# A change to a kernel

A Trainium2 kernel in raw Bass. Each change is traced through the code before it is run; then its result is given, and at the end why.

## The inputs

From the reference program:

~~~python
kernel_name = 'mk_hybrid_d2_jaxref_r8_23c462'
~~~

The reference program's inputs, by name, type and shape:

~~~text
L0_attn_a_x: float32 [8, 512, 128]
L0_attn_a_Wq: float32 [128, 64]
L0_attn_a_Wk: float32 [128, 64]
L0_attn_a_Wv: float32 [128, 128]
L0_attn_a_Wgk1: float32 [128, 16]
L0_attn_a_Wgk2: float32 [16, 64]
L0_attn_a_bgk2: float32 [64]
L0_attn_a_Wg: float32 [128, 128]
L0_attn_a_gnw: float32 [8]
L0_attn_a_Wo: float32 [128, 128]
L0_attn_b_q_w: float32 [128, 128]
L0_attn_b_q_b: float32 [128]
L0_attn_b_k_w: float32 [128, 128]
L0_attn_b_k_b: float32 [128]
L0_attn_b_v_w: float32 [128, 128]
L0_attn_b_v_b: float32 [128]
L0_attn_b_out_w: float32 [128, 128]
L0_attn_b_out_b: float32 [128]
L0_attn_b_proj: float32 [32, 8]
L0_attn_b_gamma: float32 [128]
L0_attn_b_beta: float32 [128]
L0_ffn_W1: float32 [512, 128]
L0_ffn_W2: float32 [128, 512]
L0_ffn_ln_g: float32 [128]
L0_ffn_ln_b: float32 [128]
L0_ffn_router_W: float32 [64, 128]
L0_ffn_router_b: float32 [64]
L0_ffn_raw_U: float32 [64, 128]
L0_ffn_raw_V: float32 [64, 128]
L0_ffn_gamma: float32 [1, 1, 128]
L1_attn_a_Wq: float32 [256, 128]
L1_attn_a_Wk: float32 [256, 128]
L1_attn_a_Wv: float32 [1024, 128]
L1_attn_a_Wo: float32 [128, 1024]
L1_attn_b_norm_w: float32 [128]
L1_attn_b_in_proj_w: float32 [772, 128]
L1_attn_b_conv_w: float32 [512, 4]
L1_attn_b_conv_b: float32 [512]
L1_attn_b_dt_bias: float32 [4]
L1_attn_b_A_log: float32 [4]
L1_attn_b_D: float32 [4]
L1_attn_b_gnorm_w: float32 [256]
L1_attn_b_out_proj_w: float32 [128, 256]
L1_ffn_wq: float32 [128, 128]
L1_ffn_wk: float32 [128, 128]
L1_ffn_wv: float32 [128, 128]
L1_ffn_wo: float32 [128, 128]
L1_ffn_w_router: float32 [128, 8]
L1_ffn_wg: float32 [8, 128, 384]
L1_ffn_wu: float32 [8, 128, 384]
L1_ffn_wd: float32 [8, 384, 128]
L1_ffn_g1: float32 [128]
L1_ffn_g2: float32 [128]
~~~

## The kernel

This version passes the check below. Parts that the changes do not touch are left out, as marked.

~~~python
from contextlib import ExitStack
import concourse.bass as bass
from concourse import mybir
import numpy as np
F32 = mybir.dt.float32
BF16 = mybir.dt.bfloat16
ALU = mybir.AluOpType
ACT = mybir.ActivationFunctionType
AX = mybir.AxisListType.X
P = 128
SEQS, SEQ_LEN, DIM = 8, 512, 128
TILES = SEQ_LEN // P
# ... lines 13 to 16 left out
class Steps:
    def __init__(self, eng, sem, s, per):
        self.eng, self.sem, self.s, self.per, self.n = eng, sem, s, per, 0
    def __call__(self, ins):
        ins.then_inc(self.sem, 1)
        self.n += 1
        self.eng.wait_ge(self.sem, self.s * self.per + self.n)
    def end(self):
        assert self.n == self.per, (self.n, self.per)
# ... lines 26 to 32 left out
    row = lambda v: np.broadcast_to(v.reshape(1, -1), (P, v.size))
# ... lines 34 to 124 left out
    at, out, groups = 0, {}, {}
# ... lines 126 to 131 left out
        at = -(-at // RUN) * RUN
# ... lines 133 to 142 left out
class Norm:
    def __init__(self, nc, ctx, k, name, eps, rms=False):
        sb = lambda n, shape: ctx.enter_context(nc.sbuf_tensor(f"{name}_{n}", shape, F32))
        sem = lambda n: k.semaphore(ctx, f"{name}_{n}")
        self.nc, self.k, self.eps, self.rms = nc, k, eps, rms
        self.stats_, self.mean_var = sb("stats", [P, TILES, 6]), sb("mean_var", [P, TILES, 2])
        self.guess, self.rstd, self.tmp = (sb(n, [P, TILES]) for n in ("guess", "rstd", "tmp"))
        self.dve_step, self.act_step = sem("dve_step"), sem("act_step")
        self.var_ready, self.guess_ready, self.rows_ready = sem("var_ready"), sem("guess_ready"), sem("rows_ready")
    def stats(self, dve, s, rows):
        nc, per = self.nc, 7 if self.rms else 5
        self.step = Steps(dve, self.dve_step, s, per)
# ... lines 155 to 172 left out
    def scale(self, dve, s, out, rows):
        nc, step = self.nc, self.step
        dve.wait_ge(self.guess_ready, s + 1)
        step(refine_rsqrt(nc, step, self.rstd[:, :], self.mean_var[:, :, 1], self.eps, self.guess[:, :], self.tmp[:, :]))
        for t in range(TILES):
            if self.rms:
                last = nc.vector.tensor_scalar(out(t), rows(t), self.rstd[:, t:t + 1], None, ALU.mult)
            else:
                last = nc.vector.tensor_scalar(out(t), rows(t), self.mean_var[:, t, 0:1], self.rstd[:, t:t + 1],
                                               ALU.subtract, ALU.mult)
        last.then_inc(self.rows_ready, 1)
        step.end()
# ... lines 185 to 187 left out
        last = nc.tensor.transpose(bank[:, t * P:(t + 1) * P], r, ident)
    return last
class InputNorm:
    def __init__(self, nc, ctx, k, name, eps, second_eps=None, source=None, rms=False):
        sb = lambda n, shape: ctx.enter_context(nc.sbuf_tensor(f"{name}_{n}", shape, F32))
        sem = lambda n: k.semaphore(ctx, f"{name}_{n}")
        self.source, self.rms, self.steps_after = k.x if source is None else source, rms, {}
        self.nc, self.k, self.eps = nc, k, [eps] + [second_eps] * (second_eps is not None)
        self.rows = SEQS * TILES
        self.phases = slice(0, TILES), slice(TILES, self.rows)
        self.row_stats, self.mean_var = sb("stats", [P, self.rows, 6]), sb("mean_var", [P, self.rows, 2])
        self.var = sb("var", [P, self.rows])
        self.guess, self.tmp = sb("guess", [P, self.rows]), sb("tmp", [P, self.rows])
        self.rstd = [sb(f"rstd{n}", [P, self.rows]) for n in range(len(self.eps))]
        self.vector_step, self.scalar_step = sem("vector_step"), sem("scalar_step")
        self.var_ready, self.guess_ready = sem("var_ready"), sem("guess_ready")
        self.rows_ready = [sem(f"rows_ready{n}") for n in range(len(self.eps))]
    def statistics(self, dve, phase):
# ... lines 206 to 208 left out
        step, ready = self.step, phase * len(self.eps)
        rows = self.phases[phase]
        for at in range(rows.start, rows.stop, TILES):
# ... lines 212 to 218 left out
        rstd = [r[:, rows] for r in self.rstd]
# ... lines 220 to 235 left out
        self.steps_after[phase] = step.n
    def first_guesses(self, act, phase):
        nc, rows = self.nc, self.phases[phase]
# ... lines 239 to 244 left out
    def scale(self, s, out, n=0, signal=None):
        for t in range(TILES):
            row = bass.ds(s * TILES + t, 1)
            last = self.nc.vector.tensor_scalar(out(t), self.k.x[:, row, :], self.mean_var[:, row, 0], self.rstd[n][:, row],
                                                ALU.subtract, ALU.mult)
        last.then_inc(signal or self.rows_ready[n], 1)
def gla_stage(nc, k, n_stage):
    with ExitStack() as ctx:
        sb = lambda name, shape: ctx.enter_context(nc.sbuf_tensor("gla_" + name, shape, F32))
        sem = lambda name: k.semaphore(ctx, "gla_" + name)
        outer = InputNorm(nc, ctx, k, "gla_outer", 1e-5)
        xn, xT = sb("xn", [P, TILES, P]), sb("xT", [P, 512])
# ... lines 257 to 263 left out
        dve_step, act_step, gate_step, out_taken = (sem(n) for n in ("dve_step", "act_step", "gate_step", "out_taken"))
# ... lines 265 to 271 left out
        po, pg, pm, py = p_tile[0]
        pxT, pz = p_tile[1][0:2]
        w = k.w
        with nc.Block() as block:
            @block.sync
            def _(sp):
                k.load_later_parameters(sp)
# ... lines 279 to 320 left out
            def _(act):
# ... lines 322 to 330 left out
                def decays(s):
# ... lines 332 to 376 left out
                    transpose_tiles(nc, pe, pxT, lambda t: xn[:, t, :], w("ident")).then_inc(xnT_ready, 1)
# ... lines 378 to 420 left out
def ffn_stage(nc, k, n_stage):
    NB = 64
    LOG1P = log1p_series()
    with ExitStack() as ctx:
        sb = lambda name, shape: ctx.enter_context(nc.sbuf_tensor(f"ffn{n_stage}_{name}", shape, F32))
        sem = lambda name: k.semaphore(ctx, f"ffn{n_stage}_{name}")
        w = k.w
        outer = InputNorm(nc, ctx, k, f"ffn{n_stage}_outer", 1e-5, 1e-5)
        xin, xinT = sb("xin", [P, TILES, P]), sb("xinT", [P, 512])
# ... lines 430 to 437 left out
        chain_step, dve_step, act_step, out_taken = (sem(n) for n in ("chain_step", "dve_step", "act_step", "out_taken"))
# ... lines 439 to 444 left out
        pxT, pyT, pr, pz, ph0, ph1, plat, py = k.banks
# ... lines 446 to 450 left out
                def _(sp):
                    sp.wait_ge(k.zero_set, 1)
                    for rows in k.slot_rows[0]:
                        sp.dma_start(rows.rearrange("(t p) d -> p t d", p=P),
                                     k.zero[:, :].unsqueeze(1).broadcast_to([P, rows.shape[0] // P, P])).then_inc(k.slots_cleared, 16)
                @block.gpsimd
                def _(pool):
                    pool.wait_ge(k.expert_loaded, 16)
                    high, low = k.expert_parts[:, 0, :], k.expert_parts[:, 1, :]
                    runs = [slice(a, a + RUN) for a in range(0, high.shape[1], RUN)]
                    for n, run in enumerate(runs):
                        nc.gpsimd.tensor_copy(high[:, run], k.expert_whole[:, run]).then_inc(k.expert_high, 1)
                        pool.wait_ge(k.expert_high, n + 1)
                        nc.gpsimd.tensor_tensor(low[:, run], k.expert_whole[:, run], high[:, run], ALU.subtract).then_inc(k.expert_low, 1)
                    pool.wait_ge(k.expert_low, len(runs))
# ... lines 466 to 577 left out
                    transpose_tiles(nc, pe, pyT, lambda t: yn[:, t, :], w("ident")).then_inc(ynT_done, 1)
                    pe.wait_ge(outer.rows_ready[0], s + 1)
                    transpose_tiles(nc, pe, pxT, lambda t: xin[:, t, :], w("ident")).then_inc(xinT_done, 1)
# ... lines 581 to 598 left out
                    transpose_tiles(nc, pe, pz, lambda t: hz[:, t, :], w("ident")).then_inc(hzT_done, 1)
# ... lines 600 to 618 left out
def favor_stage(nc, k, n_stage):
# ... lines 620 to 624 left out
    with ExitStack() as ctx:
        sb = lambda name, shape: ctx.enter_context(nc.sbuf_tensor("favor_" + name, shape, F32))
        sem = lambda name: k.semaphore(ctx, "favor_" + name)
        w = k.w
        outer = InputNorm(nc, ctx, k, "favor_outer", 1e-5)
        post = Norm(nc, ctx, k, "favor_post", 1e-6)
        xn, xnT, xin = sb("xn", [P, TILES, P]), sb("xnT", [P, 512]), sb("xin", [P, TILES, P])
# ... lines 632 to 640 left out
        dve_step, set_up, pool_set_up, xin_ready = sem("dve_step"), sem("set_up"), sem("pool_set_up"), sem("xin_ready")
        xnT_done, xnT_ready, qk_done, v_done, v_ready, qk_ready = (
            sem(n) for n in ("xnT_done", "xnT_ready", "qk_done", "v_done", "v_ready", "qk_ready"))
# ... lines 644 to 647 left out
        p_sum, p_add, p_t = k.banks[0:2], k.banks[2], k.banks[3]
        p_feat = k.banks[4:8]
        p_qk, p_v = (p_add, p_t), p_add
        p_den, p_out = p_sum, p_sum[0]
        with nc.Block() as block:
            @block.gpsimd
            def _(pool):
                nc.gpsimd.memset(vals[:, :, :], 0.0).then_inc(pool_set_up, 1)
                pool.wait_ge(pool_set_up, 1)
                nc.gpsimd.memset(vals[:, :, VW + D:VW + D + 1], 1.0).then_inc(set_up, 1)
# ... lines 658 to 768 left out
            def _(pe):
# ... lines 770 to 774 left out
                    transpose_tiles(nc, pe, p_t, lambda t: xn[:, t, :], w("ident")).then_inc(xnT_done, 1)
# ... lines 776 to 801 left out
                def sequence(s, more):
                    def scores(c):
                        tokens = slice(c * P, (c + 1) * P)
# ... lines 805 to 824 left out
                    def sums(c):
                        tokens = slice(c * P, (c + 1) * P)
# ... lines 827 to 877 left out
def taylor_stage(nc, k, n_stage):
# ... lines 879 to 884 left out
    with ExitStack() as ctx:
        sb = lambda name, shape: ctx.enter_context(nc.sbuf_tensor("taylor_" + name, shape, F32))
        sem = lambda name: k.semaphore(ctx, "taylor_" + name)
        w = k.w
        outer = InputNorm(nc, ctx, k, "taylor_outer", 1e-5)
        xin, xinT = sb("xin", [P, TILES, P]), sb("xinT", [P, 512])
# ... lines 891 to 894 left out
        dve_step = sem("dve_step")
# ... lines 896 to 898 left out
        den_done, den_ready, sum_done, y_ready = sem("den_done"), sem("den_ready"), sem("sum_done"), sem("y_ready")
        out_done, out_taken = sem("out_done"), sem("out_taken")
        p_score, p_den, p_sum, p_out = k.banks[0:4], k.banks[4], k.banks[5:7], k.banks[7]
        def causal(b):
# ... lines 903 to 1001 left out
                        last = nc.tensor.transpose(p_score[t][:, 256:384], xin[:, t, :], w("ident"))
# ... lines 1003 to 1106 left out
def attention_stage(nc, k, n_stage):
# ... lines 1108 to 1120 left out
    with ExitStack() as ctx:
        sb = lambda name, shape, dt=F32: ctx.enter_context(nc.sbuf_tensor(f"attn{n_stage}_{name}", shape, dt))
        sem = lambda name: k.semaphore(ctx, f"attn{n_stage}_{name}")
        w = k.w
        outer = InputNorm(nc, ctx, k, f"attn{n_stage}_outer", 1e-5, 1e-6)
        ident = sb("ident", [P, P], BF16)
# ... lines 1127 to 1136 left out
        set_up, vals_cleared, dve_step, rec_step = sem("set_up"), sem("pool_set_up"), sem("dve_step"), sem("rec_step")
# ... lines 1138 to 1148 left out
        turned_done, norm_ready, back_done, back_ready, o_done, xin_ready, h_ready = (
# ... lines 1150 to 1155 left out
        front = lambda s: s < SEQS
        with nc.Block() as block:
# ... lines 1158 to 1160 left out
                nc.vector.tensor_copy(ident[:, :], w("ident")).then_inc(set_up, 1)
# ... lines 1162 to 1334 left out
            def _(act):
# ... lines 1336 to 1367 left out
                def take_normed(s):
# ... lines 1369 to 1371 left out
                    nc.scalar.copy(normedT[:, :], p_m[:, :]).then_inc(back_ready, 1)
# ... lines 1373 to 1458 left out
            def _(pe):
                k.await_parameters(pe, "moe")
                mm = nc.tensor.matmul
                pe.wait_ge(set_up, 1)
                def turn_rows(s):
# ... lines 1464 to 1468 left out
                    transpose_tiles(nc, pe, p_m, lambda t: xr[:, t, :], w("ident")).then_inc(xrT_done, 1)
# ... lines 1470 to 1572 left out
                def turn_sums(s, n):
# ... lines 1574 to 1583 left out
                    transpose_tiles(nc, pe, p_m, lambda t: attn[:, n, t * P:(t + 1) * P], w("ident")).then_inc(turned_done, 1)
                def turn_back(s):
# ... lines 1586 to 1588 left out
                    transpose_tiles(nc, pe, p_m, lambda t: normed[:, t, :], w("ident")).then_inc(back_done, 1)
# ... lines 1590 to 1650 left out
def expert_stage(nc, k, n_stage):
# ... lines 1652 to 1660 left out
    DEPTH, AHEAD = 6, 4
# ... lines 1662 to 1666 left out
    with ExitStack() as ctx:
        sb = lambda name, shape, dt=F32: ctx.enter_context(nc.sbuf_tensor(f"moe{n_stage}_{name}", shape, dt))
        sem = lambda name: k.semaphore(ctx, f"moe{n_stage}_{name}")
# ... lines 1670 to 1681 left out
        xin, parts = sb("xin", [P, DEPTH, P]), sb("parts", [P, 4, 2, P], BF16)
        gate, prod, prodT = (sb(n, [P, 2, HIDDEN]) for n in ("gate", "prod", "prodT"))
        result, picked = sb("result", [P, DEPTH, P]), sb("picked", [P, PICKS, PLACES, P])
        dve_step = sem("dve_step")
# ... lines 1686 to 1695 left out
        p_t, p_logits, p_count = k.banks[0:2], k.banks[2:5], k.banks[5]
        p_x, p_turned, p_up, p_down, p_gate = k.banks[0], k.banks[1], k.banks[2:4], k.banks[4], k.banks[6:8]
# ... lines 1698 to 1703 left out
        with nc.Block() as block:
            @block.sync
            def _(sp):
                def load(i):
                    if i in FIRST_TILE:
                        part = part_of_tile(i)
                        sp.wait_ge(sent[part], (used + 1) * PART_ROWS[part] * PICKS * 16)
                    if i >= DEPTH:
                        sp.wait_ge(turned, i - DEPTH + 1)
                    sp.dma_start(xin[:, i % DEPTH, :], tile_rows(rows_in, i)).then_inc(loaded[i % DEPTH], 16)
                def store(i):
                    sp.wait_ge(result_ready, i + 1)
                    sp.dma_start(tile_rows(rows_out, i), result[:, i % DEPTH, :]).then_inc(stored[i % DEPTH], 16)
                for i in range(-AHEAD, TOTAL):
                    if i + AHEAD < TOTAL:
                        load(i + AHEAD)
                    if i >= 2:
                        store(i - 2)
                store(TOTAL - 2)
                store(TOTAL - 1)
                for n in range(DEPTH):
                    sp.wait_ge(stored[n], last_store(len(PART_ROWS) - 1, n) * 16)
            @block.vector
            def _(dve):
                k.await_parameters(dve, "moe")
# ... lines 1729 to 1737 left out
                def route(part):
# ... lines 1739 to 1761 left out
                    nc.vector.tensor_tensor(e_top[:, rows, :], top[:, rows, :], top[:, rows, 0:1].broadcast_to([P, n_rows, 8]), ALU.subtract).then_inc(top_ready, 1)
# ... lines 1763 to 1788 left out
                    step(nc.vector.tensor_tensor_scan(flat(running_), w("ones")[:, 0:n_rows * EXPERTS], flat(count_), 0.0, ALU.mult, ALU.add))
# ... lines 1790 to 1798 left out
                    step(nc.vector.tensor_tensor_scan(ends[:, :], w("ones")[:, 0:EXPERTS], tiles[:, :], 0.0, ALU.mult, ALU.add))
# ... lines 1800 to 1841 left out
                def low(i):
                    dve.wait_ge(high_ready, i + 1)
                    nc.vector.scalar_tensor_tensor(parts[:, i % 4, 1, :], p_x[:, 0:P], w("attn_g2"), parts[:, i % 4, 0, :], ALU.mult,
                                                   ALU.subtract).then_inc(low_ready, 1)
# ... lines 1846 to 1881 left out
            def _(pool):
                for row in range(EARLY_SEQS * TILES):
                    if row == 0:
                        pool.wait_ge(norm.vector_step, norm.steps_after[0])
                    if row == TILES:
                        pool.wait_ge(norm.vector_step, norm.steps_after[1])
                    last = nc.gpsimd.tensor_scalar(hr[:, row, :], k.h[:, row, :], norm.rstd[0][:, row:row + 1], None, ALU.mult)
                    if row % TILES == TILES - 1:
                        last.then_inc(hr_ready, 1)
                pool.wait_ge(k.slots_cleared, 16 * len(PART_ROWS))
                for part in range(len(PART_ROWS)):
                    pool.wait_ge(slot_ready, part + 1)
                    pool.wait_ge(hr_ready, min(EARLY_SEQS, -(-FIRST_ROW[part + 1] // TILES)))
                    if FIRST_ROW[part + 1] > EARLY_SEQS * TILES:
                        pool.wait_ge(later_hr_ready, -(-FIRST_ROW[part + 1] // TILES) - EARLY_SEQS)
                    for row in range(FIRST_ROW[part], FIRST_ROW[part + 1]):
                        for n in range(PICKS):
                            at = bass.IndirectOffsetOnAxis(ap=slot[:, n, row:row + 1], axis=0)
                            nc.gpsimd.indirect_dma_start(out=rows_in[part][:, :], out_offset=at, in_=hr[:, row, :], in_offset=None).then_inc(sent[part], 16)
                for part in range(len(PART_ROWS)):
                    for n in range(DEPTH):
                        pool.wait_ge(stored[n], last_store(part, n) * 16)
                    for row in range(FIRST_ROW[part], FIRST_ROW[part + 1]):
                        if row >= PLACES:
                            pool.wait_ge(second_added, row - PLACES + 1)
                        for n in range(PICKS):
                            at = bass.IndirectOffsetOnAxis(ap=slot[:, n, row:row + 1], axis=0)
                            nc.gpsimd.indirect_dma_start(out=picked[:, n, row % PLACES, :], out_offset=None, in_=rows_out[part][:, :],
                                                         in_offset=at).then_inc(fetched[row % PLACES], 16)
            @block.scalar
            def _(act):
                k.await_parameters(act, "moe")
# ... lines 1914 to 1916 left out
                def exponentials(part):
                    rows = slice(FIRST_ROW[part], FIRST_ROW[part + 1])
                    act.wait_ge(top_ready, part + 1)
                    nc.scalar.activation(e_top[:, rows, :], e_top[:, rows, :], ACT.Exp).then_inc(e_ready, 1)
                for s in range(SEQS):
# ... lines 1922 to 1924 left out
                    nc.scalar.activation(hrT[:, s % 2, :], p_t[s % 2][:, :], ACT.Identity, scale=w("attn_g2"), bias=k.const(0.0)).then_inc(hrT_ready, 1)
                    if s == 0:
                        act.wait_ge(norm.vector_step, norm.steps_after[1])
# ... lines 1928 to 1934 left out
                def high(i):
                    act.wait_ge(turned, i + 1)
                    nc.scalar.activation(parts[:, i % 4, 0, :], p_x[:, 0:P], ACT.Identity, scale=w("attn_g2"), bias=k.const(0.0)).then_inc(high_ready, 1)
                def silu(i):
# ... lines 1939 to 1941 left out
                    nc.scalar.activation(gate[:, i % 2, :], p_gate[i % 2][:, 0:HIDDEN], ACT.Silu).then_inc(gate_ready, 1)
                def take_turned(i):
                    act.wait_ge(prod_turned, i + 1)
                    nc.scalar.copy(prodT[:, i % 2, :], p_turned[:, 0:HIDDEN]).then_inc(prodT_ready, 1)
# ... lines 1946 to 1955 left out
            def _(pe):
                k.await_parameters(pe, "moe")
                mm = nc.tensor.matmul
                def turn_rows(s):
# ... lines 1960 to 1965 left out
                    transpose_tiles(nc, pe, p_t[s % 2], lambda t: hr[:, s * TILES + t, :], w("ident")).then_inc(hrT_done, 1)
                def route_rows(s):
                    pe.wait_ge(hrT_ready, s + 1)
                    group = next(n for n, (_, last) in enumerate(GROUPS_OF) if s < last)
# ... lines 1970 to 1973 left out
                def count_rows(part):
# ... lines 1975 to 1978 left out
                    mm(p_count[:, 0:size], w("ones"), held_[:, 0:size], start=True, stop=True)
                    mm(p_count[:, P:P + size], w("causal"), held_[:, 0:size], start=True, stop=True).then_inc(counted, 1)
# ... lines 1981 to 1991 left out
                def turn_slots(i):
# ... lines 1993 to 1996 left out
                    nc.tensor.transpose(p_x[:, 0:P], xin[:, i % DEPTH, :], w("ident")).then_inc(turned, 1)
# ... lines 1998 to 2002 left out
                def up(i):
# ... lines 2004 to 2010 left out
                    up_product(p_gate[i % 2], i, owners[i]).then_inc(gate_done, 1)
# ... lines 2012 to 2022 left out
                def turn_product(i):
# ... lines 2024 to 2026 left out
                    for m in range(HT):
                        ins = nc.tensor.transpose(p_turned[:, m * P:(m + 1) * P], prod[:, i % 2, m * P:(m + 1) * P], w("ident"))
# ... lines 2029 to 2036 left out
                    if i >= 2:
                        down(i - 2)
                    if 1 <= i <= TOTAL:
                        turn_product(i - 1)
# ... lines 2041 to 2046 stand in the diff
        sem = lambda name: k.semaphore(ctx, "ssd_" + name)
        w = k.w
        outer = InputNorm(nc, ctx, k, "ssd_outer", 1e-5, 1e-5)
        gnorm = Norm(nc, ctx, k, "ssd_gnorm", 1e-5, rms=True)
        xin, xn, xnT = sb("xin", [P, TILES, P]), sb("xn", [P, TILES, P]), sb("xnT", [P, 512])
        padded, conv, chan = sb("padded", [P, 4, 515]), sb("conv", [P, 4, 512]), sb("chan", [P, 4, 512])
        zs = sb("zs", [P, TILES, INNER])
        a_rate = sb("a_rate", [P, H])
        raw, u, dt, da = (sb(n, [P, TILES, H]) for n in ("raw", "u", "dt", "da"))
        tok = sb("tok", [P, 2, 384])
        decays = sb("decays", [P, 2, 3 * H])
        after_da, seg = sb("after_da", [P, TILES, H, P]), sb("seg", [P, 2, H, P])
        cb, mix = sb("cb", [P, 2, P]), sb("mix", [P, 2, H, P])
        xdt, xdecay = sb("xdt", [P, 2, H, HD]), sb("xdecay", [P, 2, H, HD])
        state, faded = sb("state", [P, 2, H, HD]), sb("faded", [P, H, HD])
        y, skip, yn, ynT = sb("y", [P, TILES, INNER]), sb("skip", [P, 2, INNER]), sb("yn", [P, TILES, INNER]), sb("ynT", [P, 2, 512])
        dve_step, conv_step, dt_step, act_step, set_up = (sem(n) for n in ("dve_step", "conv_step", "dt_step", "act_step", "set_up"))
        xnT_done, xnT_ready, chan_done, padded_ready, conv_ready, chan_ready, z_done, zs_ready, dt_done, raw_ready, u_ready, da_ready = (
            sem(n) for n in ("xnT_done", "xnT_ready", "chan_done", "padded_ready", "conv_ready", "chan_ready", "z_done", "zs_ready",
                             "dt_done", "raw_ready", "u_ready", "da_ready"))
# ... lines 2067 to 2088 stand in the diff
                        step(nc.vector.scalar_tensor_tensor(dt[:, :, :], dt[:, :, :], LOG1P[n], u[:, :, :], ALU.add, ALU.mult))
                    step(nc.vector.scalar_tensor_tensor(dt[:, :, :], raw[:, :, :], 0.0, dt[:, :, :], ALU.max, ALU.add))
                    nc.vector.scalar_tensor_tensor(da[:, :, :], dt[:, :, :], -1.0, a_rate[:, :].unsqueeze(1).broadcast_to([P, TILES, H]),
                                                   ALU.mult, ALU.mult).then_inc(da_ready, 1)
                    step.end()
                def convolve(s, m):
                    step = Steps(dve, conv_step, s * 4 + m, 2)
                    dve.wait_ge(padded_ready, s * 4 + m + 1)
                    cw = w("ssd_conv_w")
                    for tap in range(3):
                        last = nc.vector.scalar_tensor_tensor(conv[:, m, :], padded[:, m, tap:tap + 512], cw[:, 4 * m + tap:4 * m + tap + 1],
                                                              conv[:, m, :], ALU.mult, ALU.add)
                        if tap < 2:
# ... lines 2102 to 2132 stand in the diff
                        if c < TILES - 1:
                            dve.wait_ge(add_done, s * (TILES - 1) + c + 1)
                            if c == 0:
                                nc.vector.tensor_copy(state[:, 1, :, :], add).then_inc(state_ready, 1)
                            else:
                                step(nc.vector.tensor_tensor(faded[:, :, :], state[:, b, :, :], per_head(decays[:, b, 2 * H:3 * H], HD), ALU.mult))
                                nc.vector.tensor_tensor(state[:, 1 - b, :, :], faded[:, :, :], add, ALU.add).then_inc(state_ready, 1)
                        yc = y[:, c, :]
                        yh = yc.rearrange("p (h d) -> p h d", d=HD)
                        if c > 0:
                            dve.wait_ge(off_done, s * (TILES - 1) + c)
                            off = p_off[:, 0:INNER].rearrange("p (h d) -> p h d", d=HD)
                            step(nc.vector.tensor_tensor(yh, off, per_head(decays[:, b, 0:H], HD), ALU.mult))
                            step(nc.vector.tensor_tensor(skip[:, b, :], skip[:, b, :], yc, ALU.add))
                        dve.wait_ge(diag_done, s * TILES + c + 1)
                        step(nc.vector.tensor_tensor(skip[:, b, :], p_diag[:, 0:INNER], skip[:, b, :], ALU.add))
                        dve.wait_ge(zs_ready, (s + 1) * 2)
                        nc.vector.tensor_tensor(yc, skip[:, b, :], zs[:, c, :], ALU.mult).then_inc(y_ready, 1)
# ... lines 2151 to 2183 stand in the diff
                nc.scalar.preload_act_table_set("natural_log_exp_and_others")
                act.wait_ge(set_up, 1)
                nc.scalar.activation(a_rate[:, :], w("ssd_a_log"), ACT.Exp).then_inc(set_up, 1)
                act.wait_ge(set_up, 2)
                outer.first_guesses(act, 0)
                def turn_rows(s):
                    act.wait_ge(xnT_done, s + 1)
                    nc.scalar.activation(xnT[:, :], p_xn[:, :], ACT.Identity, scale=w("ssd_norm_w"), bias=k.const(0.0)).then_inc(xnT_ready, 1)
                def channels(s, m):
                    act.wait_ge(chan_done, s * 4 + m + 1)
                    nc.scalar.copy(padded[:, m, 3:515], p_chan[:, :])
                    nc.scalar.activation(conv[:, m, :], p_chan[:, :], ACT.Identity, scale=w("ssd_conv_w")[:, 4 * m + 3:4 * m + 4],
                                         bias=w("ssd_conv_b")[:, m:m + 1]).then_inc(padded_ready, 1)
                def exp_of_time(s):
                    step = Steps(act, act_step, s, 1)
                    act.wait_ge(raw_ready, s + 1)
                    step(nc.scalar.activation(u[:, :, :], raw[:, :, :], ACT.Abs))
                    nc.scalar.activation(u[:, :, :], u[:, :, :], ACT.Exp, scale=-1.0).then_inc(u_ready, 1)
                    step.end()
                def silu_channels(s):
                    for m in range(4):
                        act.wait_ge(conv_ready, s * 4 + m + 1)
                        nc.scalar.activation(chan[:, m, :], conv[:, m, :], ACT.Silu).then_inc(chan_ready, 1)
                def silu_gates(s):
# ... lines 2208 to 2249 stand in the diff
            @block.tensor
            def _(pe):
                k.await_parameters(pe, "ssd")
                mm = nc.tensor.matmul
                def turn_rows(s):
                    pe.wait_ge(outer.rows_ready[1], s + 1)
                    transpose_tiles(nc, pe, p_xn, lambda t: xn[:, t, :], w("ident")).then_inc(xnT_done, 1)
                def channels(s, m):
# ... lines 2258 to 2261 left out
                    mm(p_chan[:, :], w("ssd_wx")[:, m * P:(m + 1) * P], xnT[:, :], start=True, stop=True).then_inc(chan_done, 1)
                def times_and_gates(s):
                    for t in range(TILES):
                        last = mm(p_dt[:, t * H:(t + 1) * H], xnT[:, t * P:(t + 1) * P], w("ssd_wdt"), start=True, stop=True)
                    last.then_inc(dt_done, 1)
                    pe.wait_ge(padded_ready, (s + 1) * 4)
                    for n in range(2):
# ... lines 2269 to 2303 stand in the diff
                            pe.wait_ge(state_ready, s * (TILES - 1) + c)
                            pe.wait_ge(y_ready, s * TILES + c)
                            mm(p_off[:, 0:INNER], chan[:, 3, tokens], state[:, c % 2, :, :], start=True, stop=True).then_inc(off_done, 1)
# ... lines 2307 to 2331 stand in the diff
                                      start=(n == 0), stop=(n == 1))
                    last.then_inc(out_done, 1)
                turn_rows(0)
# ... lines 2335 to 2340 stand in the diff
class Kit:
    FIRST = 128
    def __init__(self, nc):
        self.nc, self.semaphores = nc, []
# ... lines 2345 to 2351 left out
STAGE = {"gla": gla_stage, "ffn": ffn_stage, "favor": favor_stage, "taylor": taylor_stage, "ssd": ssd_stage}
CONSTS = (0.0, 1e-12, 1e-5, 1e-6, 1.0, -0.5 * float(np.log(32.0)), 4.0 / 32.0 ** 0.5)
def program(nc, x_dram, w_dram, out_dram, places, groups, width):
    k = Kit(nc)
    with ExitStack() as ctx:
# ... lines 2357 to 2360 left out
        k.psum = ctx.enter_context(nc.psum_tensor("bank", [P, 8, 512], F32))
        k.banks = [k.psum[:, n, :] for n in range(8)]
# ... lines 2363 to 2373 left out
        def w(name):
            at, rows, cols = places[name]
            group = next(g for g, (a, z) in groups.items() if a <= at < z)
            at -= groups[group][0]
            return held[group][0:rows, at:at + cols]
# ... lines 2379 to 2382 left out
        def await_parameters(eng, group):
            eng.wait_ge(loaded["common"], 16)
            eng.wait_ge(loaded[group], 16)
# ... lines 2386 to 2394 left out
        k.await_parameters = await_parameters
# ... lines 2396 to 2399 left out
        turn = next((n for n, name in enumerate(stages) if name not in EARLY), len(stages))
# ... lines 2401 to 2403 left out
        k.slot_rows = [[nc.dram_tensor(f"slot_rows_{n}{part}", (tiles * P, P), F32, kind="Internal").ap() for part, tiles in enumerate(PART_TILES)]
# ... lines 2405 to 2418 left out
        with nc.Block() as block:
            @block.sync
            def _(sp):
                sp.dma_start(k.x[:, 0:TILES, :], x_tiles[:, 0:TILES, :]).then_inc(k.x_loaded[0], 16)
                for g in FIRST_LOADED:
                    load(sp, g)
                sp.dma_start(k.x[:, TILES:, :], x_tiles[:, TILES:, :]).then_inc(k.x_loaded[1], 16)
            @block.vector
            def _(dve):
                nc.vector.memset(k.zero[:, :], 0.0).then_inc(k.zero_set, 1)
                for n, v in enumerate(CONSTS):
                    nc.vector.memset(consts[:, n:n + 1], v).then_inc(consts_set, 1)
                nc.vector.memset(k.spare[:, :], 0.0).then_inc(consts_set, 1)
                dve.wait_ge(consts_set, len(CONSTS) + 1)
# ... lines 2433 to 2451 left out
            def _(sp):
                for g in groups:
                    if g != SPLIT:
                        sp.wait_ge(loaded[g], 16)
                sp.dma_start(out_tiles, k.x[:, :, :]).then_inc(stored, 16)
                sp.wait_ge(stored, 16)
# ... lines 2458 to 2464 left out
    for name, (at, rows, cols) in places.items():
# ... lines 2466 to 2473 left out
~~~

## The check

Each version is built for the chip and then run in the instruction-level simulator with its race detector on. The run must end, and the outputs must be finite and agree with the reference within bounds. A version can fail by a data race, a semaphore race, a deadlock, NaN or inf, wrong values, a read of memory that it has not written, or a refusal by the build. The simulator fills memory that was never written with NaN and refuses most reads of bytes that still belong to an earlier tile.

## Change 1, to the kernel above

~~~diff
--- before.py
+++ after.py
@@ -2041,6 +2041,7 @@
         k.slot_uses += 1
 def ssd_stage(nc, k, n_stage):
     H, HD, INNER = 4, 64, 256
+    FRONT_STEPS = 4
     LOG1P = log1p_series()
     with ExitStack() as ctx:
         sb = lambda name, shape: ctx.enter_context(nc.sbuf_tensor("ssd_" + name, shape, F32))
@@ -2067,22 +2068,24 @@
         tok_done, tok_ready, sums_done, decays_ready, after_ready, seg_done, seg_ready, cb_done, mix_ready, xdt_ready, xdecay_ready = (
             sem(n) for n in ("tok_done", "tok_ready", "sums_done", "decays_ready", "after_ready", "seg_done", "seg_ready", "cb_done",
                              "mix_ready", "xdt_ready", "xdecay_ready"))
+        first_after_ready = sem("first_after_ready")
         off_done, add_done, diag_done, state_ready, y_ready, ynT_done, ynT_ready, out_done, out_taken, xin_ready = (
             sem(n) for n in ("off_done", "add_done", "diag_done", "state_ready", "y_ready", "ynT_done", "ynT_ready", "out_done", "out_taken", "xin_ready"))
-        p_t, p_seg, p_cb, p_diag, p_off, p_add, p_z, p_small = k.banks
-        p_xn, p_chan, p_dt, p_zs = p_z, p_z, p_cb, (p_add, p_z)
-        p_yn, p_out = (p_t, p_seg), p_diag
+        p_t, p_seg, p_cb, p_diag, p_states, p_gate, p_z, p_out = k.banks
+        p_small, p_off, p_add = p_cb[:, P:2 * P], p_states[:, 0:INNER], p_states[:, INNER:2 * INNER]
+        p_xn, p_chan, p_dt, p_zs, p_yn = p_z, p_z, p_cb, (p_gate, p_z), (p_gate, p_z)
         with nc.Block() as block:
             @block.vector
             def _(dve):
                 k.await_parameters(dve, "ssd")
                 nc.vector.memset(padded[:, :, 0:3], 0.0).then_inc(set_up, 1)
                 outer.statistics(dve, 0)
-                def steps_of_time(s):
-                    step = Steps(dve, dt_step, s, 11)
+                def raw_times(s):
                     dve.wait_ge(dt_done, s + 1)
                     nc.vector.tensor_tensor(raw[:, :, :], p_dt[:, 0:TILES * H].rearrange("p (t h) -> p t h", h=H),
                                             w("ssd_dt_bias").unsqueeze(1).broadcast_to([P, TILES, H]), ALU.add).then_inc(raw_ready, 1)
+                def steps_of_time(s):
+                    step = Steps(dve, dt_step, s, 11)
                     dve.wait_ge(u_ready, s + 1)
                     step(nc.vector.tensor_scalar(dt[:, :, :], u[:, :, :], LOG1P[9], None, ALU.mult))
                     for n in range(8, -1, -1):
@@ -2102,31 +2105,32 @@
                             step(last)
                     last.then_inc(conv_ready, 1)
                     step.end()
+                def decay_rows(s, c, signal):
+                    for h in range(H):
+                        last = nc.vector.tensor_scalar(after_da[:, c, h, :], w("after"), da[:, c, h:h + 1], None, ALU.mult)
+                    last.then_inc(signal, 1)
+                per_head = lambda ap, n: ap.unsqueeze(2).broadcast_to([P, H, n])
+                def front(s, c, step):
+                    b = c % 2
+                    dve.wait_ge(tok_ready, s * TILES + c + 1)
+                    inputs = tok[:, b, 0:INNER].rearrange("p (h d) -> p h d", d=HD)
+                    nc.vector.tensor_tensor(xdt[:, b, :, :], inputs, per_head(dt[:, c, :], HD), ALU.mult).then_inc(xdt_ready, 1)
+                    step(nc.vector.tensor_tensor(skip[:, b, :], tok[:, b, 0:INNER], w("ssd_d"), ALU.mult))
+                    dve.wait_ge(decays_ready, s * TILES + c + 1)
+                    dve.wait_ge(xdt_ready, s * TILES + c + 1)
+                    nc.vector.tensor_tensor(xdecay[:, b, :, :], xdt[:, b, :, :], per_head(decays[:, b, H:2 * H], HD), ALU.mult).then_inc(xdecay_ready, 1)
+                    dve.wait_ge(cb_done, s * TILES + c + 1)
+                    step(nc.vector.tensor_tensor(cb[:, b, :], p_cb[:, 0:P], w("causal"), ALU.mult))
+                    dve.wait_ge(seg_ready, s * TILES + c + 1)
+                    nc.vector.tensor_tensor(mix[:, b, :, :], seg[:, b, :, :], cb[:, b, :].unsqueeze(1).broadcast_to([P, H, P]), ALU.mult).then_inc(mix_ready, 1)
+                def prepare(s, step):
+                    steps_of_time(s)
+                    dve.wait_ge(da_ready, s + 1)
+                    decay_rows(s, 0, first_after_ready)
+                    front(s, 0, step)
                 def sequence(s, more):
                     step = Steps(dve, dve_step, s, 22)
-                    outer.scale(s, lambda t: xin[:, t, :], signal=xin_ready)
-                    if more:
-                        outer.scale(s + 1, lambda t: xn[:, t, :], 1)
-                    per_head = lambda ap, n: ap.unsqueeze(2).broadcast_to([P, H, n])
-                    def front(c):
-                        b = c % 2
-                        if c == 0:
-                            dve.wait_ge(da_ready, s + 1)
-                            for at in range(TILES):
-                                for h in range(H):
-                                    last = nc.vector.tensor_scalar(after_da[:, at, h, :], w("after"), da[:, at, h:h + 1], None, ALU.mult)
-                                last.then_inc(after_ready, 1)
-                        dve.wait_ge(tok_ready, s * TILES + c + 1)
-                        inputs = tok[:, b, 0:INNER].rearrange("p (h d) -> p h d", d=HD)
-                        nc.vector.tensor_tensor(xdt[:, b, :, :], inputs, per_head(dt[:, c, :], HD), ALU.mult).then_inc(xdt_ready, 1)
-                        step(nc.vector.tensor_tensor(skip[:, b, :], tok[:, b, 0:INNER], w("ssd_d"), ALU.mult))
-                        dve.wait_ge(decays_ready, s * TILES + c + 1)
-                        dve.wait_ge(xdt_ready, s * TILES + c + 1)
-                        nc.vector.tensor_tensor(xdecay[:, b, :, :], xdt[:, b, :, :], per_head(decays[:, b, H:2 * H], HD), ALU.mult).then_inc(xdecay_ready, 1)
-                        dve.wait_ge(cb_done, s * TILES + c + 1)
-                        step(nc.vector.tensor_tensor(cb[:, b, :], p_cb[:, 0:P], w("causal"), ALU.mult))
-                        dve.wait_ge(seg_ready, s * TILES + c + 1)
-                        nc.vector.tensor_tensor(mix[:, b, :, :], seg[:, b, :, :], cb[:, b, :].unsqueeze(1).broadcast_to([P, H, P]), ALU.mult).then_inc(mix_ready, 1)
+                    step.n = FRONT_STEPS
                     def back(c):
                         b = c % 2
                         add = p_add[:, 0:INNER].rearrange("p (h d) -> p h d", d=HD)
@@ -2151,33 +2155,61 @@
                         if c < TILES - 1:
                             dve.wait_ge(state_ready, s * (TILES - 1) + c + 1)
                         dve.wait_ge(y_ready, s * TILES + c + 1)
-                    front(0)
                     for c in range(TILES):
-                        if c + 1 < TILES:
-                            front(c + 1)
+                        if 0 < c < TILES - 1:
+                            front(s, c + 1, step)
                         back(c)
                         if more:
+                            if c == TILES - 1:
+                                raw_times(s + 1)
                             convolve(s + 1, c)
+                    if more:
+                        prepare(s + 1, step)
                     gnorm.stats(dve, s, lambda t: y[:, t, :])
                     gnorm.scale(dve, s, lambda t: yn[:, t, :], lambda t: y[:, t, :])
                     if more:
-                        steps_of_time(s + 1)
+                        front(s + 1, 1, step)
                     xs = k.x[:, bass.ds(s * TILES, TILES), :]
                     dve.wait_ge(xin_ready, s + 1)
                     step(nc.vector.tensor_tensor(xs, xs, xin[:, :, :], ALU.add))
                     dve.wait_ge(out_done, s + 1)
                     step(nc.vector.tensor_tensor(xs, xs, p_out[:, :].rearrange("p (t d) -> p t d", d=P), ALU.add))
                     carry_wait(nc, k.spare).then_inc(out_taken, 1)
-                    step.end()
-                outer.scale(0, lambda t: xn[:, t, :], 1)
                 outer.statistics(dve, 1)
                 for m in range(4):
                     convolve(0, m)
-                steps_of_time(0)
                 carry_wait(nc, k.spare).then_inc(out_taken, 1)
+                raw_times(0)
+                step = Steps(dve, dve_step, 0, FRONT_STEPS)
+                prepare(0, step)
+                front(0, 1, step)
+                step.end()
                 with dve.Fori(0, SEQS - 1) as s:
                     sequence(s, True)
                 sequence(SEQS - 1, False)
+            @block.gpsimd
+            def _(pool):
+                k.await_parameters(pool, "ssd")
+                def rows(s, out, n, signal):
+                    for t in range(TILES):
+                        row = s * TILES + t
+                        last = nc.gpsimd.tensor_scalar(out[:, t, :], k.x[:, row, :], outer.mean_var[:, row, 0:1], outer.rstd[n][:, row:row + 1],
+                                                       ALU.subtract, ALU.mult)
+                    last.then_inc(signal, 1)
+                pool.wait_ge(outer.vector_step, outer.steps_after[0])
+                rows(0, xn, 1, outer.rows_ready[1])
+                pool.wait_ge(outer.vector_step, outer.steps_after[1])
+                for s in range(SEQS):
+                    pool.wait_ge(da_ready, s + 1)
+                    for c in range(1, TILES):
+                        for h in range(H):
+                            last = nc.gpsimd.tensor_scalar(after_da[:, c, h, :], w("after"), da[:, c, h:h + 1], None, ALU.mult)
+                        last.then_inc(after_ready, 1)
+                    if s + 1 < SEQS:
+                        pool.wait_ge(xnT_done, s + 1)
+                        rows(s + 1, xn, 1, outer.rows_ready[1])
+                    pool.wait_ge(out_taken, s + 1)
+                    rows(s, xin, 0, xin_ready)
             @block.scalar
             def _(act):
                 k.await_parameters(act, "ssd")
@@ -2208,42 +2240,47 @@
                     for n in range(2):
                         act.wait_ge(z_done, s * 2 + n + 1)
                         nc.scalar.activation(zs[:, 2 * n:2 * n + 2, :], p_zs[n][:, :].rearrange("p (t d) -> p t d", d=INNER), ACT.Silu).then_inc(zs_ready, 1)
+                def chunk(s, c):
+                    b = c % 2
+                    if c >= 2:
+                        act.wait_ge(y_ready, s * TILES + c - 1)
+                    act.wait_ge(tok_done, s * TILES + c + 1)
+                    nc.scalar.copy(tok[:, b, :], p_t[:, 0:384]).then_inc(tok_ready, 1)
+                    act.wait_ge(sums_done, s * TILES + c + 1)
+                    nc.scalar.activation(decays[:, b, :], p_small[:, 0:3 * H], ACT.Exp).then_inc(decays_ready, 1)
+                    act.wait_ge(seg_done, s * TILES + c + 1)
+                    nc.scalar.activation(seg[:, b, :, :], p_seg[:, :].rearrange("p (h i) -> p h i", i=P), ACT.Exp).then_inc(seg_ready, 1)
+                def prepare(s):
+                    exp_of_time(s)
+                    silu_channels(s)
+                    silu_gates(s)
+                    nc.scalar.preload_act_table_set("natural_log_exp_and_others")
+                    chunk(s, 0)
                 def sequence(s, more):
-                    nc.scalar.preload_act_table_set("natural_log_exp_and_others")
                     if more:
                         turn_rows(s + 1)
-                    for c in range(TILES):
-                        b = c % 2
-                        if c >= 2:
-                            act.wait_ge(y_ready, s * TILES + c - 1)
-                        act.wait_ge(tok_done, s * TILES + c + 1)
-                        nc.scalar.copy(tok[:, b, :], p_t[:, 0:384]).then_inc(tok_ready, 1)
-                        act.wait_ge(sums_done, s * TILES + c + 1)
-                        nc.scalar.activation(decays[:, b, :], p_small[:, 0:3 * H], ACT.Exp).then_inc(decays_ready, 1)
-                        act.wait_ge(seg_done, s * TILES + c + 1)
-                        nc.scalar.activation(seg[:, b, :, :], p_seg[:, :].rearrange("p (h i) -> p h i", i=P), ACT.Exp).then_inc(seg_ready, 1)
-                        if more and c > 0:
+                    for c in range(1, TILES):
+                        if c > 1:
+                            chunk(s, c)
+                        if more:
                             channels(s + 1, c - 1)
                     if more:
                         channels(s + 1, TILES - 1)
+                        act.wait_ge(y_ready, (s + 1) * TILES)
+                        prepare(s + 1)
                     gnorm.first_guess(act, s)
-                    if more:
-                        exp_of_time(s + 1)
                     for n in range(2):
                         act.wait_ge(ynT_done, s * 2 + n + 1)
                         nc.scalar.activation(ynT[:, n, :], p_yn[n][:, :], ACT.Identity, scale=w("ssd_gnorm_w")[:, n:n + 1],
                                              bias=k.const(0.0)).then_inc(ynT_ready, 1)
                     if more:
-                        act.wait_ge(y_ready, (s + 1) * TILES)
-                        silu_channels(s + 1)
-                        silu_gates(s + 1)
+                        chunk(s + 1, 1)
                 turn_rows(0)
                 outer.first_guesses(act, 1)
                 for m in range(4):
                     channels(0, m)
-                exp_of_time(0)
-                silu_channels(0)
-                silu_gates(0)
+                prepare(0)
+                chunk(0, 1)
                 with act.Fori(0, SEQS - 1) as s:
                     sequence(s, True)
                 sequence(SEQS - 1, False)
@@ -2269,35 +2306,38 @@
                         for t in (2 * n, 2 * n + 1):
                             last = mm(p_zs[n][:, t % 2 * INNER:(t % 2 + 1) * INNER], xnT[:, t * P:(t + 1) * P], w("ssd_wz"), start=True, stop=True)
                         last.then_inc(z_done, 1)
+                def front(s, c):
+                    tokens = slice(c * P, (c + 1) * P)
+                    if c == 0:
+                        pe.wait_ge(da_ready, s + 1)
+                    else:
+                        pe.wait_ge(decays_ready, s * TILES + c)
+                    for n, name in enumerate(("causal", "after", "ones")):
+                        last = mm(p_small[:, n * H:(n + 1) * H], w(name), da[:, c, :], start=True, stop=True)
+                    last.then_inc(sums_done, 1)
+                    if c == 0:
+                        pe.wait_ge(chan_ready, (s + 1) * 4)
+                    else:
+                        pe.wait_ge(tok_ready, s * TILES + c)
+                    for m in range(3):
+                        last = nc.tensor.transpose(p_t[:, m * P:(m + 1) * P], chan[:, m, tokens], w("ident"))
+                    last.then_inc(tok_done, 1)
+                    if c > 0:
+                        pe.wait_ge(mix_ready, s * TILES + c)
+                    mm(p_cb[:, 0:P], chan[:, 2, tokens], chan[:, 3, tokens], start=True, stop=True).then_inc(cb_done, 1)
+                    if c == 0:
+                        pe.wait_ge(first_after_ready, s + 1)
+                    else:
+                        pe.wait_ge(after_ready, s * (TILES - 1) + c)
+                    if c > 0:
+                        pe.wait_ge(seg_ready, s * TILES + c)
+                    for h in range(H):
+                        last = mm(p_seg[:, h * P:(h + 1) * P], after_da[:, c, h, :], w("causal"), start=True, stop=True)
+                    last.then_inc(seg_done, 1)
                 def sequence(s, more):
                     if more:
                         pe.wait_ge(zs_ready, (s + 1) * 2)
                         turn_rows(s + 1)
-                    def front(c):
-                        tokens = slice(c * P, (c + 1) * P)
-                        if c == 0:
-                            pe.wait_ge(da_ready, s + 1)
-                        else:
-                            pe.wait_ge(decays_ready, s * TILES + c)
-                        for n, name in enumerate(("causal", "after", "ones")):
-                            last = mm(p_small[:, n * H:(n + 1) * H], w(name), da[:, c, :], start=True, stop=True)
-                        last.then_inc(sums_done, 1)
-                        if c == 0:
-                            pe.wait_ge(chan_ready, (s + 1) * 4)
-                        else:
-                            pe.wait_ge(tok_ready, s * TILES + c)
-                        for m in range(3):
-                            last = nc.tensor.transpose(p_t[:, m * P:(m + 1) * P], chan[:, m, tokens], w("ident"))
-                        last.then_inc(tok_done, 1)
-                        if c > 0:
-                            pe.wait_ge(mix_ready, s * TILES + c)
-                        mm(p_cb[:, 0:P], chan[:, 2, tokens], chan[:, 3, tokens], start=True, stop=True).then_inc(cb_done, 1)
-                        pe.wait_ge(after_ready, s * TILES + c + 1)
-                        if c > 0:
-                            pe.wait_ge(seg_ready, s * TILES + c)
-                        for h in range(H):
-                            last = mm(p_seg[:, h * P:(h + 1) * P], after_da[:, c, h, :], w("causal"), start=True, stop=True)
-                        last.then_inc(seg_done, 1)
                     def back(c):
                         tokens = slice(c * P, (c + 1) * P)
                         if c > 0:
@@ -2307,25 +2347,27 @@
                         if c < TILES - 1:
                             pe.wait_ge(xdecay_ready, s * TILES + c + 1)
                             mm(p_add[:, 0:INNER], tok[:, c % 2, INNER:384], xdecay[:, c % 2, :, :], start=True, stop=True).then_inc(add_done, 1)
-                        if c == 0:
-                            pe.wait_ge(out_taken, s + 1)
                         pe.wait_ge(mix_ready, s * TILES + c + 1)
                         for h in range(H):
                             last = mm(p_diag[:, h * HD:(h + 1) * HD], mix[:, c % 2, h, :], xdt[:, c % 2, h, :], start=True, stop=True)
                         last.then_inc(diag_done, 1)
-                    front(0)
                     for c in range(TILES):
-                        if c + 1 < TILES:
-                            front(c + 1)
+                        if 0 < c < TILES - 1:
+                            front(s, c + 1)
                         back(c)
                         if more:
                             channels(s + 1, c)
                     if more:
                         times_and_gates(s + 1)
+                        front(s + 1, 0)
+                        pe.wait_ge(zs_ready, (s + 2) * 2)
                     pe.wait_ge(gnorm.rows_ready, s + 1)
                     for n in range(2):
                         transpose_tiles(nc, pe, p_yn[n], lambda t: yn[:, t, n * P:(n + 1) * P], w("ident")).then_inc(ynT_done, 1)
+                    if more:
+                        front(s + 1, 1)
                     pe.wait_ge(ynT_ready, (s + 1) * 2)
+                    pe.wait_ge(out_taken, s + 1)
                     for t in range(TILES):
                         for n in range(2):
                             last = mm(p_out[:, t * P:(t + 1) * P], ynT[:, n, t * P:(t + 1) * P], w("ssd_wo")[:, n * P:(n + 1) * P],
@@ -2335,6 +2377,8 @@
                 for m in range(4):
                     channels(0, m)
                 times_and_gates(0)
+                front(0, 0)
+                front(0, 1)
                 with pe.Fori(0, SEQS - 1) as s:
                     sequence(s, True)
                 sequence(SEQS - 1, False)
~~~

### Trace

**Step 1. Hunks in order.**
- `FRONT_STEPS = 4` is added, and so is the semaphore `first_after_ready`.
- Banks are renamed: 0 `p_t`, 1 `p_seg`, 2 `p_cb`, 3 `p_diag`, 4 `p_states` (`p_off`, `p_add`), 5 `p_gate`, 6 `p_z`, 7 `p_out`. `p_small` moves to columns 128..255 of bank 2, and `p_yn` moves to banks 5 and 6.
- DVE: `raw_times` is split off, `front` is hoisted, `decay_rows` and `prepare` are new, chunks 0 and 1 of the next sequence run early, and the row scaling leaves DVE.
- Pool: a new block writes `xn`, `xin` and `after_da[:, 1..3]`, and waits on `outer.vector_step`, `da_ready`, `xnT_done`, `out_taken`.
- ACT: `chunk` and `prepare` are new; the table preload moves.
- PE: `front(s, c)` is hoisted, the `out_taken` wait moves to `p_out`, and a wait on `zs_ready` is added.

**Step 2. Do the DVE step counts still add up?**
Before the loop, `front` twice gives 2+2=4, and `step.end()` sees 4. In `sequence`, `step.n` starts at 4. Chunks 2 and 3 add 4. `back` adds 4 (diag), 6 (off and skip for c=1..3) and 2 (faded at c=1,2), which is 12. The next fronts add 4 and the end adds 2. That reaches 26 = 22+4, so the next sequence starts at its own 4. The last sequence ends at 22. `steps_of_time` makes 1+9+1=11. The counts agree.

**Step 3. Does anything wait in a ring at the turn from s to s+1?**
PE after `back(3)`: channels, dt, gates, `front(s+1, 0)`, which waits `da_ready` s+2. DVE: `raw_times(s+1)` needs `dt_done` s+2, issued before the z products. ACT waits `y_ready` (s+1)*4, then `raw_ready`, and gives `u_ready`. DVE runs `convolve(s + 1, 3)`, then `prepare` gives `da_ready` and `first_after_ready`. ACT gives `chan_ready`, `zs_ready`, and chunk 0. DVE passes `front(s+1, 0)`, then gnorm; PE turns `yn`, runs `front(s+1, 1)`, then waits `ynT_ready`, which ACT gives before `chunk(s+1, 1)`. Pool needs `out_taken` s+1: the carry before the loop gives 1 and sequence s-1 gives s+1. `after_ready` counts 3 per sequence and PE waits s*3+c. No ring appears in the printed lines; the waits of `channels` on PE are left out.

**Step 4. Pool's operands.**
All are SBUF, with `[P, 1]` scalars. `pool.wait_ge(outer.vector_step, outer.steps_after[0])` reads a number set while the vector block is traced, which precedes this block. Whether the final step covers `rstd[1]` lies in left-out lines. `xn` is overwritten only after `xnT_done` s+1. `xin` is overwritten only after `out_taken` s+1, which follows the add of s-1. `k.x` of sequence s changes only after `xin_ready`, on the last Pool read of those rows. This holds.

**Step 5. Reused SBUF buffers.**
Is `da` overwritten under a reader? PE's sums of chunk 3 end before `decays_ready`, and Pool's reads before `after_ready`, hence before `seg_ready`; DVE waits both in `front(s, 3)`. `chan` and `zs` are rewritten after `y_ready` (s+1)*4, which follows `off_done` for c=3. `tok[:, 0]` was last read by the add of c=2, and DVE waited `add_done`. Clean.

**Step 6. Banks 3 to 7.**
Bank 4: PE writes off(c), then add(c). DVE takes `add_done` first for c<3, and PE's next off waits `y_ready` s*4+c. At c=3 no add follows. The sharing is ordered. Bank 3: `y_ready` for c>0, and `mix_ready` of the next sequence for c=0. Banks 5 and 6: `zs_ready` (s+2)*2 before `p_yn`, `ynT_ready` before the next `turn_rows`. Bank 7: `out_taken` s+1.

**Step 7. Bank 2, PE against ACT.**
`p_small` formerly had its own bank. Now ACT's `activation(decays[:, b, :], p_small[:, 0:3 * H], ACT.Exp)` reads bank 2. What keeps PE from writing `p_cb[:, 0:P]` in the same bank meanwhile?
PE `front(0, 0)`: sums, `sums_done`, three transposes, `tok_done`, then `mm(p_cb[:, 0:P], ...)` with no wait at c=0. ACT: waits `tok_done`, copies `tok`, waits `sums_done`, reads `p_small`. Nothing orders that read with the cb product. At c>0 PE waits `mix_ready` s*4+c, which concerns chunk c-1 and so says nothing of chunk c's decays. The question stays open on every trip.
The byte ranges are disjoint (columns 0..127 against 128..139). The Trainium skill's PSUM page states that two engines touching one bank in the same quadrants at once collide even on different columns, and that guarding must be by bank and quadrant rather than by address.

**Step 8. Bank 2, PE against DVE.**
DVE reads `p_cb[:, 0:P]` after `decays_ready` and `cb_done` of chunk c. That wait orders it behind ACT's read, so DVE and ACT are safe. PE's next sums wait only `decays_ready` s*4+c. Before the loop: `front(0, 1)` waits `decays_ready` 1, then writes `p_small`. DVE at that value still runs the `xdecay` product and then reads `p_cb` for chunk 0. PE's only work between is seg(0), held by `first_after_ready`, which DVE gave before `front`. So sums(1) and the read of cb(0) can run together.
Middle trip: `front(s, 3)` follows `back(1)`, whose `mix_ready` is chunk 1's. It waits `decays_ready` s*4+3, while DVE may still be reading cb(2). Again no line orders them. The wait on `mix_ready` stands after the sums, in front of the cb product, too late for them.
In the old code the sums went to another bank, so that late wait sufficed.

**Step 9. The dt product in bank 2.**
`p_dt` is written after `back(3)`, which waited `mix_ready` of chunk 3; DVE had by then read cb(3) and seen `decays_ready`. The next sums wait `da_ready`, after `raw_times` read it. Closed.

**Step 10. Weighing.**
Values, counts and waits otherwise hold. The open fault is bank 2: cb(c) against ACT's decays read, and sums(c+1) against DVE's cb read, unordered in the printed code. Both are disjoint in bytes, so a detector that works by address alone, or by accidental timing, could let them by; the check names bank conflicts as races. The forecast is a data race in bank 2, met first around `front(0, 0)` and `front(0, 1)` of the SSD stage.

Verdict before the run: it fails with a data race (chance of passing: 36 in 100).

### Result

The version failed with a data race.

~~~text
PsumBankConflict: PSUM bank conflict (core 0): Activation READ(bank) and the earlier PE WRITE(bank) both use PSUM bank 2, partitions 0-31, and nothing orders them: the earlier instruction is PE instruction #8219 and engine Activation is only synchronized with PE instructions through #8218.
Prior Instruction I-21719 :  PE Matmult out=[dt.float32@bank_set+1024:[[4096, 128], [1, 128]]] in=[dt.float32@ssd_chan_set+1536:[[2048, 128], [1, 128]], dt.float32@ssd_chan_set+1024:[[2048, 128], [1, 128]]] start_tensor_calc=True stop_tensor_calc=True tile_size=(128, 128) tile_position=(0, 0)  update:S[ssd_cb_done]++1
Current Instruction I-21545 : ACT Activation wait:S[ssd_sums_done]>=1 out=[dt.float32@ssd_decays_set:[[24, 128], [1, 12]]] in=[dt.float32@bank_set+1152:[[4096, 128], [1, 12]], 0, 1, 0] func=ActivationFunctionType.Exp  update:S[ssd_decays_ready]++1
~~~

## Trying a fix

Step 7 found it: PE #8219, the `ssd_cb_done` product, meets the Activation read at `bank_set+1152`, synchronized only through #8218, the last transpose. Step 8's DVE conflict has the same source. Putting `p_small` in free columns 384..511 of `p_t`, whose sole reader is ACT, removes both.

~~~diff
--- before.py
+++ after.py
@@ -2073,5 +2073,5 @@
             sem(n) for n in ("off_done", "add_done", "diag_done", "state_ready", "y_ready", "ynT_done", "ynT_ready", "out_done", "out_taken", "xin_ready"))
         p_t, p_seg, p_cb, p_diag, p_states, p_gate, p_z, p_out = k.banks
-        p_small, p_off, p_add = p_cb[:, P:2 * P], p_states[:, 0:INNER], p_states[:, INNER:2 * INNER]
+        p_small, p_off, p_add = p_t[:, 3 * P:4 * P], p_states[:, 0:INNER], p_states[:, INNER:2 * INNER]
         p_xn, p_chan, p_dt, p_zs, p_yn = p_z, p_z, p_cb, (p_gate, p_z), (p_gate, p_z)
         with nc.Block() as block:
~~~

ACT waits `tok_done` before either read of bank 0, so both sums and transposes are finished. The next chunk's sums wait for the previous `decays_ready`, which follows ACT's `tok` copy too; at c=0, `da_ready` supplies that order. Bank 2 keeps `cb` and `p_dt`, guarded by `mix_ready` and `da_ready`. No count changes, and the columns fit. The remaining risk is a second fault, such as one in left-out waits or Pool's new work, which the first conflict hid. Chance of passing: 86 in 100.

The patched version passed the check.

The run confirms that the moved sums satisfy the detector; the patched version was not run on a chip. The patch cures the fault, adds no wait and gives up no printed overlap, since the next sums already waited `decays_ready`. Another place is `front` on PE: keep bank 2, wait for chunk c's `decays_ready` before the cb product, and move the `mix_ready` wait before the sums. That would add order, and it was not run.

## Why change 1 failed

The Trainium skill's PSUM page gives the rule: order two engines by bank and quadrant, since disjoint columns of one bank still collide. Before the change `p_small` was a bank of its own, so neither the cb product nor DVE's read of `p_cb` met it there.

A chip would be at risk: the page measures a TensorE write overlapping a ScalarE read as `PSUM_COLLISION`, with mostly wrong data for the reader. How often they overlap here was not measured.

The trace in hindsight. The forecast was right, and step 7 decided it by asking what orders ACT's decays read against the cb product. One clause of step 10 is false: it says that the check names bank conflicts as races, but the check as printed lists a data race and says nothing of banks. The message shows that the detector goes by bank, which settles step 10's doubt about one that works by address alone. The clause of step 8 that DVE and ACT are safe is false as well: `decays_ready` orders DVE's read of cb(c) behind ACT's read for the same chunk, but not before ACT's read for the next one. Ahead of the loop, `chunk(0, 1)` waits only `tok_done` and `sums_done` before its decays read, and PE gives both without waiting for DVE's read of cb(0), so the two reads of bank 2 are unordered. The skill's page counts read against read as a collision; the patch removes this pair too, since `p_small` leaves bank 2. Step 2's counts hold.

Step 8's second fault, sums(c+1) against DVE's read of `p_cb`, is not named by the message. The patched version lacks it, since the sums now go to bank 0, which DVE does not read in the printed lines. Step 3 left the waits of `channels` open, and step 4 left open whether `outer.steps_after` covers `rstd[1]`; both rest on left-out lines, and the patched version's pass shows neither failing there.

To carry over. When a change moves a PSUM operand into another operand's bank, list every engine that reads or writes that bank in the same quadrants and find a wait for each pair across engines, two reads included; disjoint columns order nothing. Check also that an old wait still stands before the first write to the shared bank, not after it.
